# A change to a kernel

A Trainium2 kernel in raw Bass. Each change is traced through the code before it is run; then its result is given, and at the end why.

## The inputs

The reference program's inputs, by name, type and shape:

~~~text
L0_attn_x: float32 [2, 1024, 256]
L0_attn_Wqk: float32 [256, 256]
L0_attn_bqk: float32 [256]
L0_attn_Wv: float32 [256, 256]
L0_attn_bv: float32 [256]
L0_attn_Wu: float32 [256, 256]
L0_attn_bu: float32 [256]
L0_attn_Wo: float32 [256, 256]
L0_attn_bo: float32 [256]
L0_attn_ln_g: float32 [256]
L0_attn_ln_b: float32 [256]
L0_ffn_gate_w: float32 [8, 256]
L0_ffn_w1: float32 [8, 512, 256]
L0_ffn_w2: float32 [8, 256, 512]
L0_ffn_w3: float32 [8, 512, 256]
~~~

## The kernel

This version passes the check below. Parts that the changes do not touch are left out, as marked.

~~~python
import math
from contextlib import ExitStack
import concourse.bass as bass
from concourse import mybir
F32 = mybir.dt.float32
F16 = mybir.dt.float16
I32 = mybir.dt.int32
ALU = mybir.AluOpType
ACT = mybir.ActivationFunctionType
AX = mybir.AxisListType
P = 128
D = 256
KD = D // P
TOKENS = 2048
BATCHES = 2
TT = TOKENS // P
TB = TT // BATCHES
NP = TT // 2
HD = 16
E = 8
I = 512
IC = I // P
TOPK = 2
ST = TOPK * TOKENS // P + E - 1
PADS = ST - TOPK * TOKENS // P
WCOLS = 2 * KD * I + IC * D
W1, W3, W2 = 0, KD * I, 2 * KD * I
ROW = D + 2
AC = E + 4 * D
GATE, WU, WQ, WO = 0, E, E + D, E + 3 * D
SCALE = 64.0
K_SCALE = SCALE
V_SCALE = 2.0 * SCALE
KV_SCALE = 1.0 / K_SCALE
EPS = 1e-5
BIG = 1e30
CH = 4
XM = CH + (TT - CH) // 2
DVE_TURNED = (5, 9, 13)
DVE_LO = 13
POOL_COLS = W2
NEWTON = 3
ROUTE_WORDS = 3 * TT * E + 2 * TOPK * TT * E + 6 * TT + TOPK * TT + E * TT + 5 * E + E * E \
    + ST * (E - 1) + ST + PADS * E + PADS
RSQRT_OPS = 2 + 3 * NEWTON
def build(nc, x, wattn, wexp, params, bias_rows, out):
    ctx = ExitStack()
    with ctx:
        def sb(name, shape, dt=F32):
            return ctx.enter_context(nc.sbuf_tensor(name, shape, dt))
        def psum(name):
            return ctx.enter_context(nc.psum_tensor(name, [P, 512], F32))
        def sem(name):
            return ctx.enter_context(nc.semaphore(name))
        def view(base, start, shape, dt=F32):
            n = 1
            for s in shape:
                n *= s
            words = n if dt != F16 else n // 2
            v = base[:, start:start + words]
            if dt != F32:
                v = v.bitcast(dt)
            if len(shape) == 2:
                v = v.rearrange("p (a b) -> p a b", b=shape[1])
            if len(shape) == 3:
                v = v.rearrange("p (a b c) -> p a b c", b=shape[1], c=shape[2])
            return v
        regions = sb("regions", [P, (E + 2) * WCOLS])
        w16 = regions[:, 0:E * WCOLS].bitcast(F16).rearrange("p (e h c) -> p e h c", e=E, h=2)
        attn32 = view(regions, 9 * WCOLS, [KD * AC])
        wa16 = sb("wa16", [P, 2, KD * AC], F16)
        area = sb("area", [P, TT * D])
# ... lines 73 to 85 left out
        strict = sb("strict", [P, P], F16)
        ones = sb("ones", [P, P], F16)
        kv_mask = sb("kv_mask", [P, P])
        rev = sb("rev", [P, E])
        before = sb("before", [P, E, E])
        step128 = sb("step128", [P, TT])
        tile_no = sb("tile_no", [P, ST])
        pad_no = sb("pad_no", [P, PADS])
        stats = sb("stats", [P, TT, 6])
        mv = sb("mv", [P, TT, 2])
        rstd = sb("rstd", [P, TT])
        m16 = sb("m16", [P, TT, E], F16)
        slot = sb("slot", [P, TOPK, TT], I32)
        gap_in = sb("gap_in", [P, TT])
        gate2 = sb("gate2", [P, TT])
        warm = sb("warm", [P, 1])
        padslot = sb("padslot", [P, PADS], I32)
        tile_expert = sb("tile_expert", [P, ST], I32)
        kv16 = sb("kv16", [P, BATCHES, 2, KD * P], F16)
        kvm = sb("kvm", [P, KD, P])
        log_scale = sb("log_scale", [P, 1])
        newton = sb("newton", [P, 2, TT])
        shift = sb("shift", [P, TT])
        kv32 = [view(area, 512 * r, [2 * D]) for r in range(CH)]
        krow = view(area, 2048, [CH, 2 * D], F16)
        n32 = view(area, 512, [2, D])
        n16 = view(area, 1024, [2, 2 * D], F16)
        yT = view(area, 1536, [KD, 2 * P])
        z32 = view(area, 2048, [KD * 2 * P])
        z16 = view(area, 2560, [2, KD * 2 * P], F16)
        fin = view(area, 3072, [2, D])
        stats2 = view(area, 3584, [2, 6])
        mv2 = view(area, 3600, [2, 2])
        rstd2 = view(area, 3608, [2])
        stage = regions[:, E * WCOLS:(E + 2) * WCOLS]
        xg = [view(stage, 256 * r, [2 * KD, P], F16) for r in range(4)]
        meta = [view(stage, 1024 + 4 * r, [2]) for r in range(4)]
        s32 = [view(stage, 1040 + 512 * r, [I]) for r in range(2)]
        h32 = [view(stage, 2064 + 512 * r, [I]) for r in range(2)]
        h16 = [view(stage, 3088 + 512 * r, [2, I], F16) for r in range(2)]
        ysb = [view(stage, 4112 + 256 * r, [D]) for r in range(2)]
        hT = [view(stage, 4624 + 512 * r, [2 * IC, P], F16) for r in range(2)]
        bank = [psum(f"bank{i}") for i in range(8)]
        ps_gate, ps_route = bank[0], bank[1]
        ps_qv, ps_kv = bank[2:4] + bank[6:8], bank[4:6]
        ps_x, ps_u = ps_qv, bank[0:2]
        ps_a, ps_b = bank[0:2], bank[2:4]
        ps_y = bank[4:6]
        ps_c0, ps_c1 = bank[6], bank[7]
        slots = nc.dram_tensor("slots", [ST * P, ROW], F32, kind="Internal").ap()
        x_first = sem("x_first")
        x_mid = sem("x_mid")
        x_last = sem("x_last")
        attn_loaded = sem("attn_loaded")
        bias_loaded = sem("bias_loaded")
        raw_loaded = [sem(f"raw_loaded{e}") for e in range(E)]
        pool_const = sem("pool_const")
        consts_ready = sem("consts_ready")
        log_scale_set = sem("log_scale_set")
        qv_bias_loaded = sem("qv_bias_loaded")
        bias_hi = sem("bias_hi")
        bias_scaled = sem("bias_scaled")
        bias_lo = sem("bias_lo")
        warm_done = sem("warm_done")
        attn_hi = sem("attn_hi")
        attn_lo = sem("attn_lo")
        w_hi = sem("w_hi")
        w_scaled = sem("w_scaled")
        w_lo_pool = sem("w_lo_pool")
        w_lo_0 = sem("w_lo_0")
        w_lo = sem("w_lo")
        shift_ready = sem("shift_ready")
        st_done = sem("st_done")
        mv_done = sem("mv_done")
        rstd_done = sem("rstd_done")
        xn_ready = sem("xn_ready")
        xh_ready = sem("xh_ready")
        xl_ready = sem("xl_ready")
        xl_dve = sem("xl_dve")
        x_turned = sem("x_turned")
        xT_act = sem("xT_act")
        xT_dve = sem("xT_dve")
        scores_done = sem("scores_done")
        route_step = sem("route_step")
        gap_ready = sem("gap_ready")
        gexp_ready = sem("gexp_ready")
        mask_ready = sem("mask_ready")
        ranks_done = sem("ranks_done")
        gate_ready = sem("gate_ready")
        slot_ready = sem("slot_ready")
        scattered1 = [sem(f"scattered1_{g}") for g in range(TT // CH)]
        pads_scattered = sem("pads_scattered")
        gate2_placed = sem("gate2_placed")
        scattered2 = sem("scattered2")
        base_written = sem("base_written")
        qv_done = sem("qv_done")
        exps_ready = sem("exps_ready")
        kv32_ready = sem("kv32_ready")
        kh_ready = sem("kh_ready")
        kl_ready = sem("kl_ready")
        kT_done = sem("kT_done")
        kv_mm = sem("kv_mm")
        kvm_ready = sem("kvm_ready")
        kv_hi = sem("kv_hi")
        kv_ready = sem("kv_ready")
        xg_loaded = [sem(f"xg_loaded{r}") for r in range(4)]
        meta_loaded = [sem(f"meta_loaded{r}") for r in range(4)]
        hT_done = [sem(f"hT_done{r}") for r in range(2)]
        a_done = sem("a_done")
        b_done = sem("b_done")
        s_ready = sem("s_ready")
        h_ready = sem("h_ready")
# ... lines 198 to 221 left out
        def wait(eng, semaphore, value):
            if not (isinstance(value, int) and value <= 0):
                eng.wait_ge(semaphore, value)
        def is_first(s):
            return isinstance(s, int) and s == 0
        def hold(eng, semaphore, value):
            eng.wait_ge(semaphore, value)
            eng.sem_inc(held, 1)
# ... lines 230 to 234 left out
        STEPS = [(2, NP // BATCHES + 1, 0), (NP // BATCHES + 1, NP + 1, 1)]
        TAIL = range(4 * (NP + 1), ST)
        block = ctx.enter_context(nc.Block())
        @block.sync
        def _(sp):
# ... lines 240 to 246 left out
            def load_expert(e):
                sp.dma_start(regions[:, (e + 2) * WCOLS:(e + 3) * WCOLS], wexp[e]).then_inc(raw_loaded[e], 16)
            for e in range(E - 1):
                load_expert(e)
            sp.wait_ge(attn_lo, 1 + KD)
            load_expert(E - 1)
            def transpose_k(g):
                sp.wait_ge(kl_ready, CH * (g + 1))
                sp.dma_start_transpose(kT[:, CH * g:CH * (g + 1), :, :].rearrange("p t c i -> p (t c) i"),
                                       krow[:, :, :].rearrange("p t d -> p (t d)")).then_inc(kT_done, 16)
# ... lines 257 to 262 left out
            for g in range(TT // CH):
                sp.wait_ge(scattered1[g], 16 * CH)
            sp.wait_ge(pads_scattered, 16 * PADS)
            sp.wait_ge(scattered2, 16 * TT)
            sp.wait_ge(w_lo, E - 2)
            def load_x(t, r, first=False):
                if not first:
                    hold(sp, b_done, t - 3)
                sp.dma_start_transpose(
                    xg[r], slots16[bass.ds(t, 1), :, 0:2 * D].rearrange("a p c -> (a p) c")
                ).then_inc(xg_loaded[r], 16)
            def slot_step(t, r, first=False, more=True):
                r2 = r % 2
                hold(sp, hl_ready, t + 1)
# ... lines 277 to 294 left out
            for t in TAIL:
                slot_step(t, t % 4, more=t + 3 < ST)
            sp.wait_ge(y_added, 16 * ST)
            sp.wait_ge(fin_added, 16 * NP)
        @block.gpsimd
        def _(pool):
# ... lines 301 to 305 left out
            g.memset(padrow[:], 0.0).then_inc(pool_const, 1)
            g.memset(ones[:], 1.0).then_inc(pool_const, 1)
            g.iota(rev[:], pattern=[[-1, E]], base=E, channel_multiplier=0,
                   allow_small_or_imprecise_dtypes=True).then_inc(pool_const, 1)
# ... lines 310 to 339 left out
            for t in range(DVE_LO):
                pool.wait_ge(xh_ready, t + 1)
                g.tensor_tensor(xrow16[:, t, D:2 * D], xn32[:, t, :], xrow16[:, t, 0:D],
                                ALU.subtract).then_inc(xl_ready, 1)
            pool.wait_ge(bias_hi, 1)
            g.tensor_scalar(qv_bias32[:], qv_bias16[:], row_no[:, 0:1], None, ALU.mult).then_inc(bias_lo, 1)
            pool.wait_ge(bias_lo, 1)
            g.tensor_tensor(qv_bias16[:], qv_bias[:], qv_bias32[:], ALU.subtract).then_inc(bias_lo, 1)
            pool.wait_ge(w_scaled, 1)
            g.tensor_tensor(w16[:, 0, 1, 0:POOL_COLS], regions[:, 2 * WCOLS:2 * WCOLS + POOL_COLS],
                            w16[:, 0, 0, 0:POOL_COLS], ALU.subtract).then_inc(w_lo_pool, 1)
            def scatter(index, row):
                return g.indirect_dma_start(slots, bass.IndirectOffsetOnAxis(ap=index, axis=0), row, None)
            pool.wait_ge(slot_ready, 1)
            pool.wait_ge(xl_ready, DVE_LO)
            pool.wait_ge(xl_dve, TT - DVE_LO)
            pool.wait_ge(gate_ready, 2)
            for t in range(TT):
                scatter(slot[:, 0, t:t + 1], xrow[:, t, :]).then_inc(scattered1[t // CH], 16)
            pool.wait_ge(slot_ready, 2)
            for c in range(PADS):
                scatter(padslot[:, c:c + 1], padrow[:]).then_inc(pads_scattered, 16)
# ... lines 362 to 365 left out
            def add_expert(t, r, r2):
                hold(pool, y_ready, t + 1)
                g.indirect_dma_start(out, bass.IndirectOffsetOnAxis(ap=meta[r][:, 0:1].bitcast(I32), axis=0),
                                     ysb[r2], None, compute_op=ALU.add).then_inc(y_added, 16)
                pool.wait_ge(y_added, 16 * (t + 1))
            def add_attention(p):
                hold(pool, fin_ready, p + 1)
                g.dma_start(out_pairs[:, bass.ds(p, 1), :, :].rearrange("p a j d -> p (a j) d"), fin,
                            accum_op=ALU.add).then_inc(fin_added, 16)
                pool.wait_ge(fin_added, 16 * (p + 1))
            def step(s):
                add_expert(4 * s, 0, 0)
                add_expert(4 * s + 1, 1, 1)
                if not is_first(s):
                    add_attention(s - 1)
                add_expert(4 * s + 2, 2, 0)
                add_expert(4 * s + 3, 3, 1)
# ... lines 383 to 391 left out
        def _(act):
# ... lines 393 to 397 left out
            def x_hi(t):
                act.wait_ge(xn_ready, t + 1)
                a.activation(xrow16[:, t, 0:D], xn32[:, t, :], ACT.Copy).then_inc(xh_ready, 1)
            def xT_out(t):
                act.wait_ge(x_turned, t + 1)
                a.activation(xT[:, t, :, :].rearrange("p c i -> p (c i)"), ps_x[t % CH][:],
                             ACT.Copy).then_inc(xT_act, 1)
# ... lines 405 to 411 left out
            act.wait_ge(attn_loaded, 16)
            a.activation(wa16[:, 0, :], attn32, ACT.Copy, scale=SCALE).then_inc(attn_hi, 1)
            x_hi(CH)
            x_hi(CH + 1)
# ... lines 416 to 422 left out
            def raw(e):
                return regions[:, (e + 2) * WCOLS:(e + 3) * WCOLS]
            def hi(e):
                act.wait_ge(raw_loaded[e], 16)
                a.activation(w16[:, e, 0, :], raw(e), ACT.Copy, scale=SCALE).then_inc(w_hi, 1)
            hi(0)
            act.wait_ge(w_hi, 1)
            part = raw(0)[:, 0:POOL_COLS]
            a.activation(part, part, ACT.Copy, scale=SCALE).then_inc(w_scaled, 1)
            act.wait_ge(gap_ready, 1)
            a.activation(gate2[:], gap_in[:], ACT.Exp, scale=1.0 / SCALE).then_inc(gexp_ready, 1)
            hi(1)
            def exps(i, first=False):
                for r in range(CH):
                    t = CH * i + r
                    act.wait_ge(qv_done, t + 1)
                    if not first:
                        act.wait_ge(kl_ready, t + 1 - CH)
                        act.wait_ge(kv_mm, t + 1 - CH)
                    a.activation(kv32[r][:, 0:D], ps_qv[r][:, 0:D], ACT.Exp, bias=log_scale[:, 0:1],
                                 scale=1.0 / SCALE).then_inc(exps_ready, 1)
                    a.activation(kv32[r][:, D:2 * D], ps_qv[r][:, D:2 * D], ACT.Tanh, scale=0.5 / SCALE
                                 ).then_inc(exps_ready, 1)
            def halves(i, tiles=range(CH)):
                if i > 0:
                    act.wait_ge(kT_done, 16 * i)
                for r in tiles:
                    t = CH * i + r
                    act.wait_ge(kv32_ready, 2 * (t + 1))
                    a.activation(krow[:, r, 0:D], kv32[r][:, 0:D], ACT.Copy, bias=-SCALE
                                 ).then_inc(kh_ready, 1)
                    a.activation(kv32[r][:, 0:D], kv32[r][:, 0:D], ACT.Copy, bias=-SCALE
                                 ).then_inc(kh_ready, 1)
            def kv_halves(b):
                act.wait_ge(kvm_ready, 2 * (b + 1))
                a.activation(kv16[:, b, 0, :], kvm[:, :, :].rearrange("p c d -> p (c d)"), ACT.Copy
                             ).then_inc(kv_hi, 1)
            def u_out(p):
                act.wait_ge(u_done, p + 1)
                if p == 0:
                    act.wait_ge(bias_loaded, 32)
                for c in range(KD):
                    a.activation(uT[:, (p * KD + c) * 2 * P:(p * KD + c + 1) * 2 * P],
                                 ps_u[p % 2][:, c * 2 * P:(c + 1) * 2 * P], ACT.Identity,
                                 bias=par[:, 0, c:c + 1], scale=1.0 / SCALE).then_inc(uT_ready, 1)
            exps(0, first=True)
            act.wait_ge(w_lo_pool, 1)
            act.wait_ge(w_lo_0, 1)
            halves(0, range(2))
            hi(2)
            halves(0, range(2, CH))
            u_out(0)
            u_out(1)
            act.wait_ge(w_lo, 1)
            hi(3)
            exps(1)
            act.wait_ge(w_lo, 2)
            hi(4)
            halves(1)
            u_out(2)
            u_out(3)
            act.wait_ge(w_lo, 3)
            hi(5)
            exps(2)
            halves(2)
            kv_halves(0)
            act.wait_ge(w_lo, 4)
            hi(6)
            exps(3)
            u_out(4)
            u_out(5)
            act.wait_ge(w_lo, 5)
            hi(7)
            halves(3)
            u_out(6)
            u_out(7)
            a.activation(warm[:], log_scale[:], ACT.Silu).then_inc(warm_done, 1)
            kv_halves(1)
            def silu(t, r2):
                act.wait_ge(a_done, t + 1)
                wait(act, h_ready, t - 1)
                a.activation(s32[r2], ps_a[r2][:], ACT.Silu, scale=1.0 / SCALE).then_inc(s_ready, 1)
            def h_hi(t, r2, visit2):
                act.wait_ge(h_ready, t + 1)
                wait(act, hT_done[r2], 16 * visit2)
                a.activation(h16[r2][:, 0, :], h32[r2], ACT.Copy).then_inc(hh_ready, 1)
            def y_out(t, r, r2, visit):
                act.wait_ge(y_done, t + 1)
                act.wait_ge(meta_loaded[r], 16 * (visit + 1))
                wait(act, y_added, 16 * (t - 1))
                a.activation(ysb[r2], ps_y[r2][:, 0:D], ACT.Copy, scale=meta[r][:, 1:2]
                             ).then_inc(y_ready, 1)
            def u_gates(p):
                pair = uT[:, bass.ds(p * KD * 2 * P, KD * 2 * P)]
                if is_first(p):
                    act.wait_ge(uT_ready, KD * NP)
                a.activation(pair, pair, ACT.Silu).then_inc(gates_ready, 1)
            def n_hi(p):
                act.wait_ge(n_ready, 2 * (p + 1))
                if is_first(p):
                    act.wait_ge(kT_done, 16 * (TT // CH))
                wait(act, nT_done, p)
                a.activation(n16[:, :, 0:D], n32, ACT.Copy).then_inc(nh_ready, 1)
            def y_norm(p):
                act.wait_ge(nT_done, p + 1)
                wait(act, z_ready, p)
                for c in range(KD):
                    a.activation(yT[:, c, :], ps_c0[:, c * 2 * P:(c + 1) * 2 * P], ACT.Identity,
                                 bias=par[:, 2, c:c + 1], scale=par[:, 1, c:c + 1]).then_inc(yT_ready, 1)
            def z_hi(p):
                act.wait_ge(z_ready, p + 1)
                wait(act, f_done, p)
                a.activation(z16[:, 0, :], z32, ACT.Copy).then_inc(zh_ready, 1)
# ... lines 536 to 565 left out
            for t in TAIL:
                silu(t, t % 2)
                h_hi(t, t % 2, t // 2)
                y_out(t - 2, (t - 2) % 4, t % 2, (t - 2) // 4)
            for t in range(ST - 2, ST):
                y_out(t, t % 4, t % 2, t // 4)
        @block.vector
        def _(dve):
            v = nc.vector
            v.memset(log_scale[:], math.log(SCALE) - 1.0).then_inc(log_scale_set, 1)
            def rsqrt(y, var, ve, sq, eps, done, call):
                n = [RSQRT_OPS * call]
                def link(instruction):
                    n[0] = n[0] + 1
                    instruction.then_inc(done, 1)
                    dve.wait_ge(done, n[0])
# ... lines 582 to 588 left out
            def norm(t0, n, call):
# ... lines 590 to 601 left out
                v.scalar_tensor_tensor(shift[:, t0:t0 + n], mv[:, t0:t0 + n, 0:1].rearrange("p t a -> p (t a)"),
                                       -1.0, rstd[:, t0:t0 + n], ALU.mult, ALU.mult).then_inc(shift_ready, 1)
            def rows(t0, n):
                for t in range(t0, t0 + n):
                    v.tensor_scalar(xn32[:, t, :], area[:, t * D:(t + 1) * D], rstd[:, t:t + 1], shift[:, t:t + 1],
                                    ALU.mult, ALU.add).then_inc(xn_ready, 1)
            def attn_part(chunks, c0, c1):
                def cols(u):
                    return u.rearrange("p (k c) -> p k c", c=AC)[:, chunks, c0:c1]
                v.scalar_tensor_tensor(cols(wa16[:, 1, :]), cols(attn32), SCALE, cols(wa16[:, 0, :]),
                                       ALU.mult, ALU.subtract).then_inc(attn_lo, 1)
            def x_lo_dve(t):
                dve.wait_ge(xh_ready, t + 1)
                v.tensor_tensor(xrow16[:, t, D:2 * D], xn32[:, t, :], xrow16[:, t, 0:D],
                                ALU.subtract).then_inc(xl_dve, 1)
            def xT_out_dve(t):
                dve.wait_ge(x_turned, t + 1)
                v.tensor_copy(xT[:, t, :, :].rearrange("p c i -> p (c i)"), ps_x[t % CH][:]
                              ).then_inc(xT_dve, 1)
# ... lines 621 to 633 left out
            def expert_lo(e):
                dve.wait_ge(w_hi, e + 1)
                v.scalar_tensor_tensor(w16[:, e, 1, :], regions[:, (e + 2) * WCOLS:(e + 3) * WCOLS], SCALE,
                                       w16[:, e, 0, :], ALU.mult, ALU.subtract).then_inc(w_lo, 1)
            def k_map(t):
                r = t % CH
                dve.wait_ge(exps_ready, 2 * t + 2)
                v.scalar_tensor_tensor(kv32[r][:, 0:D], kv32[r][:, 0:D], SCALE, ps_qv[r][:, 0:D],
                                       ALU.min, ALU.max).then_inc(kv32_ready, 1)
            def v_map(t):
                r = t % CH
                dve.wait_ge(exps_ready, 2 * t + 2)
                v.scalar_tensor_tensor(kv32[r][:, D:2 * D], kv32[r][:, D:2 * D], 1.0,
                                       ps_qv[r][:, D:2 * D], ALU.add, ALU.mult).then_inc(kv32_ready, 1)
            def kv_maps(i):
                for t in range(CH * i, CH * (i + 1)):
                    k_map(t)
                    v_map(t)
            at = [TT * D - ROUTE_WORDS]
            def tmp(shape):
                n = 1
                for s in shape:
                    n *= s
                at[0] += n
                return view(area, at[0] - n, shape)
            count = [0]
            def chain(instruction, meanwhile=None, t=0):
                count[0] += 1
                instruction.then_inc(route_step, 1)
                if meanwhile:
                    meanwhile(t)
                dve.wait_ge(route_step, count[0])
# ... lines 666 to 670 left out
            over = tmp([E, TT])
            tiles, base, end, lower, freed = [tmp([E]) for _ in range(5)]
            sums = tmp([E, E])
            expf = tmp([ST, E - 1])
            expn = tmp([ST])
            padf = tmp([PADS, E])
            padn = tmp([PADS])
            def per_tile(u):
                return u.unsqueeze(2).broadcast_to([P, TT, E])
            def per_expert(u):
                return u.unsqueeze(1).broadcast_to([P, TT, E])
            dve.wait_ge(consts_ready, 1)
            dve.wait_ge(scores_done, TT)
            sc = ps_gate[:, 0:TT * E].rearrange("p (t e) -> p t e", e=E)
            chain(v.tensor_reduce(first, sc, AX.X, ALU.max))
            chain(v.tensor_tensor(hit1, sc, per_tile(first), ALU.is_equal))
            chain(v.tensor_tensor(pick, hit1, per_expert(rev[:]), ALU.mult))
            chain(v.tensor_reduce(i1, pick, AX.X, ALU.max))
            chain(v.tensor_tensor(hit1, per_expert(rev[:]), per_tile(i1), ALU.is_equal))
            chain(v.scalar_tensor_tensor(sc2, hit1, -BIG, sc, ALU.mult, ALU.add))
            chain(v.tensor_reduce(second, sc2, AX.X, ALU.max))
            v.tensor_tensor(gap_in[:], second, first, ALU.subtract).then_inc(gap_ready, 1)
            chain(v.tensor_tensor(hit2, sc2, per_tile(second), ALU.is_equal))
            chain(v.tensor_tensor(pick, hit2, per_expert(rev[:]), ALU.mult))
            chain(v.tensor_reduce(i2, pick, AX.X, ALU.max))
            chain(v.tensor_tensor(hit2, per_expert(rev[:]), per_tile(i2), ALU.is_equal))
            v.tensor_tensor(m16[:], hit1, hit2, ALU.add).then_inc(mask_ready, 1)
            dve.wait_ge(w_hi, 1)
            v.scalar_tensor_tensor(w16[:, 0, 1, POOL_COLS:WCOLS],
                                   regions[:, 2 * WCOLS + POOL_COLS:3 * WCOLS], SCALE,
                                   w16[:, 0, 0, POOL_COLS:WCOLS], ALU.mult, ALU.subtract).then_inc(w_lo_0, 1)
            dve.wait_ge(gexp_ready, 1)
            chain(v.tensor_scalar(ge1, gate2[:], SCALE, SCALE, ALU.mult, ALU.add))
            chain(v.reciprocal(gap, ge1))
            v.tensor_copy(xrow[:, :, D + 1:D + 2], gap.unsqueeze(2)).then_inc(gate_ready, 1)
            v.tensor_tensor(gate2[:], gate2[:], gap, ALU.mult).then_inc(gate_ready, 1)
            dve.wait_ge(ranks_done, 1)
            total = ps_route[:, TT * E:TT * E + E]
            chain(v.tensor_tensor(over, total.unsqueeze(2).broadcast_to([P, E, TT]),
                                  step128[:].unsqueeze(1).broadcast_to([P, E, TT]), ALU.is_gt))
            chain(v.tensor_reduce(tiles, over, AX.X, ALU.add))
            chain(v.tensor_tensor(sums, before[:], tiles.unsqueeze(1).broadcast_to([P, E, E]), ALU.mult))
            chain(v.tensor_reduce(base, sums, AX.X, ALU.add))
            chain(v.scalar_tensor_tensor(dest, per_expert(base), float(P),
                                         ps_route[:, 0:TT * E].rearrange("p (t e) -> p t e", e=E),
                                         ALU.mult, ALU.add))
            chain(v.tensor_tensor(part, hits, dest.rearrange("p t e -> p (t e)").unsqueeze(1).broadcast_to(
                [P, TOPK, TT * E]), ALU.mult))
            chain(v.tensor_reduce(slotf.rearrange("p k t -> p (k t)"),
                                  part.rearrange("p k (t e) -> p (k t) e", e=E), AX.X, ALU.add))
            v.tensor_copy(slot[:], slotf).then_inc(slot_ready, 1)
            chain(v.tensor_tensor(sums, before[:], total.unsqueeze(1).broadcast_to([P, E, E]), ALU.mult), k_map, 0)
            chain(v.tensor_reduce(lower, sums, AX.X, ALU.add), v_map, 0)
            chain(v.scalar_tensor_tensor(freed, base, float(P), lower, ALU.mult, ALU.subtract), k_map, 1)
            chain(v.tensor_tensor(padf, pad_no[:].unsqueeze(2).broadcast_to([P, PADS, E]),
                                  freed.unsqueeze(1).broadcast_to([P, PADS, E]), ALU.is_ge), v_map, 1)
            chain(v.tensor_tensor(padf, padf, total.unsqueeze(1).broadcast_to([P, PADS, E]), ALU.mult))
            chain(v.tensor_reduce(padn, padf, AX.X, ALU.add))
            v.tensor_tensor(padslot[:], padn, pad_no[:], ALU.add).then_inc(slot_ready, 1)
            chain(v.tensor_tensor(end, base, tiles, ALU.add))
            chain(v.tensor_tensor(expf, end[:, 0:E - 1].unsqueeze(1).broadcast_to([P, ST, E - 1]),
                                  tile_no[:].unsqueeze(2).broadcast_to([P, ST, E - 1]), ALU.is_le))
            chain(v.tensor_reduce(expn, expf, AX.X, ALU.add))
            v.tensor_copy(tile_expert[:], expn).then_inc(slot_ready, 1)
            def k_lo(i):
                for r in range(CH):
                    t = CH * i + r
                    dve.wait_ge(kh_ready, 2 * (t + 1))
                    v.tensor_tensor(krow[:, r, D:2 * D], kv32[r][:, 0:D], krow[:, r, 0:D],
                                    ALU.subtract).then_inc(kl_ready, 1)
            def kv_blocks(b):
                dve.wait_ge(kv_mm, TB * (b + 1))
                if b > 0:
                    dve.wait_ge(kv_ready, b)
                for c in range(KD):
                    v.tensor_tensor(kvm[:, c, :], ps_kv[c][:, 0:P], kv_mask[:], ALU.mult
                                    ).then_inc(kvm_ready, 1)
            def kv_lo(b):
                dve.wait_ge(kv_hi, b + 1)
                v.tensor_tensor(kv16[:, b, 1, :], kvm[:, :, :].rearrange("p c d -> p (c d)"),
                                kv16[:, b, 0, :], ALU.subtract).then_inc(kv_ready, 1)
            def second_gates(c):
                dve.wait_ge(scattered1[c], 16 * CH)
                v.tensor_copy(xrow[:, CH * c:CH * (c + 1), D + 1:D + 2],
                              gate2[:, CH * c:CH * (c + 1)].unsqueeze(2)).then_inc(gate2_placed, 1)
            for t in range(2, CH):
                k_map(t)
                v_map(t)
            expert_lo(1)
            k_lo(0)
            expert_lo(2)
            kv_maps(1)
            expert_lo(3)
            k_lo(1)
            for c in range(3):
                second_gates(c)
            expert_lo(4)
            second_gates(3)
            kv_maps(2)
            kv_blocks(0)
            expert_lo(5)
            k_lo(2)
            kv_lo(0)
            expert_lo(6)
            kv_maps(3)
            expert_lo(7)
            k_lo(3)
            kv_blocks(1)
            kv_lo(1)
            def h_mul(t, r2):
                dve.wait_ge(b_done, t + 1)
                dve.wait_ge(s_ready, t + 1)
                wait(dve, hh_ready, t - 1)
                v.scalar_tensor_tensor(h32[r2], ps_b[r2][:], 1.0 / SCALE, s32[r2],
                                       ALU.mult, ALU.mult).then_inc(h_ready, 1)
            def h_lo(t, r2):
                dve.wait_ge(hh_ready, t + 1)
                v.tensor_tensor(h16[r2][:, 1, :], h32[r2], h16[r2][:, 0, :], ALU.subtract
                                ).then_inc(hl_ready, 1)
            def center(p):
                dve.wait_ge(o_done, p + 1)
                if is_first(p):
                    dve.wait_ge(kT_done, 16 * (TT // CH))
# ... lines 794 to 801 left out
                for j in range(2):
                    v.tensor_scalar(n32[:, j, :], ps_c1[:, j * D:(j + 1) * D], mv2[:, j, 0:1],
                                    rstd2[:, j:j + 1], ALU.subtract, ALU.mult).then_inc(n_ready, 1)
            def n_lo(p):
                dve.wait_ge(nh_ready, p + 1)
                v.tensor_tensor(n16[:, :, D:2 * D], n32, n16[:, :, 0:D], ALU.subtract
                                ).then_inc(nl_ready, 1)
            def z_mul(p):
                dve.wait_ge(yT_ready, 2 * (p + 1))
                dve.wait_ge(gates_ready, p + 1)
                v.tensor_tensor(z32, yT[:, :, :].rearrange("p c t -> p (c t)"),
                                uT[:, bass.ds(p * KD * 2 * P, KD * 2 * P)], ALU.mult).then_inc(z_ready, 1)
            def z_lo(p):
                dve.wait_ge(zh_ready, p + 1)
                v.tensor_tensor(z16[:, 1, :], z32, z16[:, 0, :], ALU.subtract).then_inc(zl_ready, 1)
            def finish(p):
                dve.wait_ge(f_done, p + 1)
                wait(dve, fin_added, 16 * p)
                v.scalar_tensor_tensor(fin, ps_c1[:, :].rearrange("p (j d) -> p j d", d=D), 1.0 / SCALE,
                                       o_bias[:].unsqueeze(1).broadcast_to([P, 2, D]),
                                       ALU.mult, ALU.add).then_inc(fin_ready, 1)
            def step(s, b):
                t = 4 * s
# ... lines 825 to 852 left out
        def _(pe):
            mm = nc.tensor.matmul
            PASSES = ((0, 0), (0, 1), (1, 0))
            def turn_x(t):
                if t < DVE_LO:
                    pe.wait_ge(xl_ready, t + 1)
                else:
                    pe.wait_ge(xl_dve, t + 1 - DVE_LO)
                if t >= CH:
                    wait_xT(t - CH)
                for c in range(2 * KD):
                    last = mm(ps_x[t % CH][:, c * P:(c + 1) * P], xrow16[:, t, c * P:(c + 1) * P], ident[:],
                              start=True, stop=True)
                last.then_inc(x_turned, 1)
            def wait_xT(t):
                if t in DVE_TURNED:
                    pe.wait_ge(xT_dve, DVE_TURNED.index(t) + 1)
                else:
                    pe.wait_ge(xT_act, t + 1 - sum(u < t for u in DVE_TURNED))
            def score(t):
                wait_xT(t)
                for k in range(KD):
                    for n, (w, d) in enumerate(PASSES):
                        last = mm(ps_gate[:, t * E:(t + 1) * E], xT[:, t, KD * d + k, :],
                                  wa16[:, w, k * AC + GATE:k * AC + GATE + E],
                                  start=(k == 0 and n == 0), stop=(k == KD - 1 and n == 2))
                last.then_inc(scores_done, 1)
            pe.wait_ge(consts_ready, 1)
            for t in range(TT):
                turn_x(t)
                if t == CH + 2:
                    pe.wait_ge(attn_lo, 1)
                if t >= CH + 2:
                    score(t - CH - 2)
            for t in range(TT - CH - 2, TT):
                score(t)
            def qv(t):
                r = t % CH
                wait(pe, kv32_ready, 2 * (t + 1 - CH))
                mm(ps_qv[r][:], ones[0:2, :], qv_bias16[:], start=True, stop=False)
                for k in range(KD):
                    for n, (w, d) in enumerate(PASSES):
                        last = mm(ps_qv[r][:], xT[:, t, KD * d + k, :],
                                  wa16[:, w, k * AC + WQ:k * AC + WQ + 2 * D],
                                  start=False, stop=(k == KD - 1 and n == 2))
                last.then_inc(qv_done, 1)
            pe.wait_ge(attn_lo, 1 + KD)
            pe.wait_ge(bias_lo, 2)
            qv(0)
            qv(1)
            pe.wait_ge(mask_ready, 1)
            mm(ps_route[:, 0:TT * E], strict[:], m16[:, :, :].rearrange("p t e -> p (t e)"),
               start=True, stop=False)
            for s in range(1, TT):
                mm(ps_route[:, s * E:TT * E], ones[:], m16[:, 0:TT - s, :].rearrange("p t e -> p (t e)"),
                   start=False, stop=(s == TT - 1))
            for s in range(TT):
                last = mm(ps_route[:, TT * E:TT * E + E], ones[:], m16[:, s, :],
                          start=(s == 0), stop=(s == TT - 1))
            last.then_inc(ranks_done, 1)
            def kv(t):
                r = t % CH
                start, stop = t % TB == 0, t % TB == TB - 1
                pe.wait_ge(kh_ready, 2 * (t + 1))
                pe.wait_ge(kv32_ready, 2 * (t + 1))
                if t == TB:
                    pe.wait_ge(kvm_ready, KD)
                for c in range(KD):
                    last = mm(ps_kv[c][:, 0:P], kv32[r][:, c * P:(c + 1) * P],
                              kv32[r][:, D + c * P:D + (c + 1) * P], start=start, stop=stop,
                              skip_group_check=True)
                last.then_inc(kv_mm, 1)
            for t in range(2, CH):
                qv(t)
            def u_proj(p):
                if p == 1:
                    pe.wait_ge(slot_ready, 3)
                if p >= 2:
                    pe.wait_ge(uT_ready, 2 * (p - 1))
                for c in range(KD):
                    for k in range(KD):
                        at = k * AC + WU + c * P
                        for n, (w, d) in enumerate(PASSES):
                            last = mm(ps_u[p % 2][:, c * 2 * P:(c + 1) * 2 * P].rearrange("p (j i) -> p j i", j=2),
                                      wa16[:, w, at:at + P], xT[:, 2 * p:2 * p + 2, KD * d + k, :],
                                      start=(k == 0 and n == 0), stop=(k == KD - 1 and n == 2))
                last.then_inc(u_done, 1)
            u_proj(0)
            qv(CH)
            qv(CH + 1)
            u_proj(1)
            for g in range(TT // CH):
                for t in range(CH * g, CH * (g + 1)):
                    if 2 <= t < TT - CH:
                        qv(t + CH)
                    kv(t)
                if g + 1 < TT // CH:
                    u_proj(2 * g + 2)
                    u_proj(2 * g + 3)
            def expert_of(t):
                return pe.value_load(tile_expert[0:1, bass.ds(t, 1)], min_val=0, max_val=E - 1)
            def hidden(t, r, r2, visit):
                e = expert_of(t)
                pe.wait_ge(xg_loaded[r], 16 * (visit + 1))
                for bank_, col, done, taken in ((ps_a[r2], W1, a_done, s_ready), (ps_b[r2], W3, b_done, h_ready)):
                    wait(pe, taken, t - 1)
                    for k in range(KD):
                        at = col + k * I
                        for n, (w, d) in enumerate(PASSES):
                            last = mm(bank_[:], xg[r][:, KD * d + k, :],
                                      w16[:, bass.ds(e, 1), w, at:at + I].rearrange("p a c -> p (a c)"),
                                      start=(k == 0 and n == 0), stop=(k == KD - 1 and n == 2))
                    last.then_inc(done, 1)
            def down(t, r2, visit2):
                e = expert_of(t)
                pe.wait_ge(hT_done[r2], 16 * (visit2 + 1))
                wait(pe, y_ready, t - 1)
                for c in range(IC):
                    at = W2 + c * D
                    for n, (w, d) in enumerate(PASSES):
                        last = mm(ps_y[r2][:, 0:D], hT[r2][:, IC * d + c, :],
                                  w16[:, bass.ds(e, 1), w, at:at + D].rearrange("p a c -> p (a c)"),
                                  start=(c == 0 and n == 0), stop=(c == IC - 1 and n == 2))
                last.then_inc(y_done, 1)
            def q_kv(p, b):
                wait(pe, fin_ready, p)
                for j in range(2):
                    for c in range(KD):
                        for n, (w, d) in enumerate(PASSES):
                            last = mm(ps_c1[:, j * D + c * P:j * D + (c + 1) * P],
                                      kT[:, bass.ds(2 * p + j, 1), KD * d + c, :].rearrange("p a i -> p (a i)"),
                                      kv16[:, b, w, c * P:(c + 1) * P],
                                      start=(n == 0), stop=(n == 2))
                last.then_inc(o_done, 1)
            def turn(p):
                pe.wait_ge(nl_ready, p + 1)
                wait(pe, yT_ready, 2 * p)
                for c in range(KD):
                    for j in range(2):
                        for w in range(2):
                            last = mm(ps_c0[:, c * 2 * P + j * P:c * 2 * P + (j + 1) * P],
                                      n16[:, j, w * D + c * P:w * D + (c + 1) * P], ident[:],
                                      start=(w == 0), stop=(w == 1))
                last.then_inc(nT_done, 1)
            def project(p):
                pe.wait_ge(zl_ready, p + 1)
                for j in range(2):
                    for c in range(KD):
                        at = c * AC + WO
                        for n, (w, d) in enumerate(PASSES):
                            last = mm(ps_c1[:, j * D:(j + 1) * D],
                                      z16[:, d, c * 2 * P + j * P:c * 2 * P + (j + 1) * P],
                                      wa16[:, w, at:at + D],
                                      start=(c == 0 and n == 0), stop=(c == KD - 1 and n == 2))
                last.then_inc(f_done, 1)
            def step(s, b):
                t = 4 * s
# ... lines 1010 to 1026 left out
                if p is not None:
                    project(p)
            pe.wait_ge(slot_ready, 3)
            pe.wait_ge(w_lo_pool, 1)
            pe.wait_ge(w_lo_0, 1)
            pe.wait_ge(w_lo, E - 1)
            pe.wait_ge(uT_ready, 2 * NP)
# ... lines 1034 to 1043 left out
def kernel(**inputs):
# ... lines 1045 to 1047 left out
    def get(name):
        return np.ascontiguousarray(inputs["L0_" + name])
# ... lines 1050 to 1053 left out
    def chunks(w):
        e, k, m = w.shape
        return w.reshape(e, k // P, P, m).transpose(0, 2, 1, 3).reshape(e, P, k // P * m)
# ... lines 1057 to 1064 left out
    args = [nc.dram_tensor(n, a.shape, mybir.dt.from_np(a.dtype), kind="ExternalInput").ap()
            for n, a in arrays.items()]
    out = nc.dram_tensor("out", (TOKENS + P, D), F32, kind="ExternalOutput").ap()
# ... lines 1068 to 1071 left out
~~~

## The check

Each version is built for the chip and then run in the instruction-level simulator with its race detector on. The run must end, and the outputs must be finite and agree with the reference within bounds. A version can fail by a data race, a semaphore race, a deadlock, NaN or inf, wrong values, a read of memory that it has not written, or a refusal by the build. The simulator fills memory that was never written with NaN and refuses most reads of bytes that still belong to an earlier tile.

## Change 1, to the kernel above

~~~diff
--- before.py
+++ after.py
@@ -38,7 +38,7 @@
 XM = CH + (TT - CH) // 2
 DVE_TURNED = (5, 9, 13)
 DVE_LO = 13
-POOL_COLS = W2
+POOL_COLS = W2 * 3 // 4
 NEWTON = 3
 ROUTE_WORDS = 3 * TT * E + 2 * TOPK * TT * E + 6 * TT + TOPK * TT + E * TT + 5 * E + E * E \
     + ST * (E - 1) + ST + PADS * E + PADS
@@ -126,7 +126,7 @@
         ysb = [view(stage, 4112 + 256 * r, [D]) for r in range(2)]
         hT = [view(stage, 4624 + 512 * r, [2 * IC, P], F16) for r in range(2)]
         bank = [psum(f"bank{i}") for i in range(8)]
-        ps_gate, ps_route = bank[0], bank[1]
+        ps_gate, ps_route, ps_total = bank[0], bank[1], bank[4]
         ps_qv, ps_kv = bank[2:4] + bank[6:8], bank[4:6]
         ps_x, ps_u = ps_qv, bank[0:2]
         ps_a, ps_b = bank[0:2], bank[2:4]
@@ -170,6 +170,7 @@
         gap_ready = sem("gap_ready")
         gexp_ready = sem("gexp_ready")
         mask_ready = sem("mask_ready")
+        totals_done = sem("totals_done")
         ranks_done = sem("ranks_done")
         gate_ready = sem("gate_ready")
         slot_ready = sem("slot_ready")
@@ -466,9 +467,9 @@
                                  ps_u[p % 2][:, c * 2 * P:(c + 1) * 2 * P], ACT.Identity,
                                  bias=par[:, 0, c:c + 1], scale=1.0 / SCALE).then_inc(uT_ready, 1)
             exps(0, first=True)
+            halves(0, range(2))
             act.wait_ge(w_lo_pool, 1)
             act.wait_ge(w_lo_0, 1)
-            halves(0, range(2))
             hi(2)
             halves(0, range(2, CH))
             u_out(0)
@@ -695,22 +696,25 @@
             chain(v.tensor_reduce(i2, pick, AX.X, ALU.max))
             chain(v.tensor_tensor(hit2, per_expert(rev[:]), per_tile(i2), ALU.is_equal))
             v.tensor_tensor(m16[:], hit1, hit2, ALU.add).then_inc(mask_ready, 1)
-            dve.wait_ge(w_hi, 1)
-            v.scalar_tensor_tensor(w16[:, 0, 1, POOL_COLS:WCOLS],
-                                   regions[:, 2 * WCOLS + POOL_COLS:3 * WCOLS], SCALE,
-                                   w16[:, 0, 0, POOL_COLS:WCOLS], ALU.mult, ALU.subtract).then_inc(w_lo_0, 1)
+            def first_expert_rest(_):
+                dve.wait_ge(w_hi, 1)
+                v.scalar_tensor_tensor(w16[:, 0, 1, POOL_COLS:WCOLS],
+                                       regions[:, 2 * WCOLS + POOL_COLS:3 * WCOLS], SCALE,
+                                       w16[:, 0, 0, POOL_COLS:WCOLS], ALU.mult, ALU.subtract
+                                       ).then_inc(w_lo_0, 1)
             dve.wait_ge(gexp_ready, 1)
             chain(v.tensor_scalar(ge1, gate2[:], SCALE, SCALE, ALU.mult, ALU.add))
             chain(v.reciprocal(gap, ge1))
             v.tensor_copy(xrow[:, :, D + 1:D + 2], gap.unsqueeze(2)).then_inc(gate_ready, 1)
             v.tensor_tensor(gate2[:], gate2[:], gap, ALU.mult).then_inc(gate_ready, 1)
-            dve.wait_ge(ranks_done, 1)
-            total = ps_route[:, TT * E:TT * E + E]
+            dve.wait_ge(totals_done, 1)
+            total = ps_total[:, 0:E]
             chain(v.tensor_tensor(over, total.unsqueeze(2).broadcast_to([P, E, TT]),
                                   step128[:].unsqueeze(1).broadcast_to([P, E, TT]), ALU.is_gt))
             chain(v.tensor_reduce(tiles, over, AX.X, ALU.add))
             chain(v.tensor_tensor(sums, before[:], tiles.unsqueeze(1).broadcast_to([P, E, E]), ALU.mult))
             chain(v.tensor_reduce(base, sums, AX.X, ALU.add))
+            dve.wait_ge(ranks_done, 1)
             chain(v.scalar_tensor_tensor(dest, per_expert(base), float(P),
                                          ps_route[:, 0:TT * E].rearrange("p (t e) -> p t e", e=E),
                                          ALU.mult, ALU.add))
@@ -724,13 +728,14 @@
             chain(v.scalar_tensor_tensor(freed, base, float(P), lower, ALU.mult, ALU.subtract), k_map, 1)
             chain(v.tensor_tensor(padf, pad_no[:].unsqueeze(2).broadcast_to([P, PADS, E]),
                                   freed.unsqueeze(1).broadcast_to([P, PADS, E]), ALU.is_ge), v_map, 1)
-            chain(v.tensor_tensor(padf, padf, total.unsqueeze(1).broadcast_to([P, PADS, E]), ALU.mult))
+            chain(v.tensor_tensor(padf, padf, total.unsqueeze(1).broadcast_to([P, PADS, E]), ALU.mult),
+                  first_expert_rest)
             chain(v.tensor_reduce(padn, padf, AX.X, ALU.add))
             v.tensor_tensor(padslot[:], padn, pad_no[:], ALU.add).then_inc(slot_ready, 1)
-            chain(v.tensor_tensor(end, base, tiles, ALU.add))
+            chain(v.tensor_tensor(end, base, tiles, ALU.add), k_map, 2)
             chain(v.tensor_tensor(expf, end[:, 0:E - 1].unsqueeze(1).broadcast_to([P, ST, E - 1]),
-                                  tile_no[:].unsqueeze(2).broadcast_to([P, ST, E - 1]), ALU.is_le))
-            chain(v.tensor_reduce(expn, expf, AX.X, ALU.add))
+                                  tile_no[:].unsqueeze(2).broadcast_to([P, ST, E - 1]), ALU.is_le), v_map, 2)
+            chain(v.tensor_reduce(expn, expf, AX.X, ALU.add), k_map, 3)
             v.tensor_copy(tile_expert[:], expn).then_inc(slot_ready, 1)
             def k_lo(i):
                 for r in range(CH):
@@ -753,9 +758,7 @@
                 dve.wait_ge(scattered1[c], 16 * CH)
                 v.tensor_copy(xrow[:, CH * c:CH * (c + 1), D + 1:D + 2],
                               gate2[:, CH * c:CH * (c + 1)].unsqueeze(2)).then_inc(gate2_placed, 1)
-            for t in range(2, CH):
-                k_map(t)
-                v_map(t)
+            v_map(3)
             expert_lo(1)
             k_lo(0)
             expert_lo(2)
@@ -765,8 +768,8 @@
             for c in range(3):
                 second_gates(c)
             expert_lo(4)
+            kv_maps(2)
             second_gates(3)
-            kv_maps(2)
             kv_blocks(0)
             expert_lo(5)
             k_lo(2)
@@ -901,14 +904,15 @@
             qv(0)
             qv(1)
             pe.wait_ge(mask_ready, 1)
+            for s in range(TT):
+                last = mm(ps_total[:, 0:E], ones[:], m16[:, s, :],
+                          start=(s == 0), stop=(s == TT - 1))
+            last.then_inc(totals_done, 1)
             mm(ps_route[:, 0:TT * E], strict[:], m16[:, :, :].rearrange("p t e -> p (t e)"),
                start=True, stop=False)
             for s in range(1, TT):
-                mm(ps_route[:, s * E:TT * E], ones[:], m16[:, 0:TT - s, :].rearrange("p t e -> p (t e)"),
-                   start=False, stop=(s == TT - 1))
-            for s in range(TT):
-                last = mm(ps_route[:, TT * E:TT * E + E], ones[:], m16[:, s, :],
-                          start=(s == 0), stop=(s == TT - 1))
+                last = mm(ps_route[:, s * E:TT * E], ones[:], m16[:, 0:TT - s, :].rearrange("p t e -> p (t e)"),
+                          start=False, stop=(s == TT - 1))
             last.then_inc(ranks_done, 1)
             def kv(t):
                 r = t % CH
@@ -926,7 +930,7 @@
                 qv(t)
             def u_proj(p):
                 if p == 1:
-                    pe.wait_ge(slot_ready, 3)
+                    pe.wait_ge(slot_ready, 2)
                 if p >= 2:
                     pe.wait_ge(uT_ready, 2 * (p - 1))
                 for c in range(KD):
~~~

### Trace

1. Hunks in order.
 - `POOL_COLS` goes from `W2` = 2048 to 1536. This moves the split of expert 0's low half between Pool and Vector.
 - `ps_total` = `bank[4]` is a new name for the bank that is also `ps_kv[0]` and later `ps_y[0]`.
 - `totals_done` is one new semaphore.
 - Scalar: `halves(0, range(2))` moves ahead of the waits on `w_lo_pool` and `w_lo_0`.
 - Vector: expert 0's rest becomes `first_expert_rest`, run behind the `padf` multiply. `total` is read from bank 4 after `totals_done`, and the `ranks_done` wait moves down to `dest`.
 - Vector: `k_map(2)`, `v_map(2)` and `k_map(3)` move into the last three chains, and `v_map(3)` follows. `kv_maps(2)` goes ahead of `second_gates(3)`.
 - TensorE: the totals come first, into bank 4; the rank group then ends with `ranks_done`. `u_proj(1)` waits for `slot_ready` 2 instead of 3.

2. Split of expert 0. Does any column get the wrong scale or no writer? Pool writes low columns 0:1536 from raw data that Scalar scaled in place (`part = raw(0)[:, 0:POOL_COLS]`). Vector writes 1536:3072 from unscaled raw data times `SCALE`. The ranges are disjoint and cover `WCOLS` = 2·2·512 + 4·256 = 3072. Scalar scales only after `act.wait_ge(w_hi, 1)`, so `hi(0)` read clean data. Vector also waits for `w_hi` 1. All columns are covered.

3. Raw expert 0 lies at regions 2·WCOLS, where `hi(2)` writes `w16[:, 2]`. Does the later `first_expert_rest` still read before that? Both waits, on `w_lo_pool` and `w_lo_0`, stand directly before `hi(2)`; only `halves(0, range(2))` has left their shadow. That order is kept.

4. Bank 4 contents. The totals group runs s = 0..15 with `start` at 0 and `stop` at 15, columns 0:8. `totals_done` sits on the last matmul, and the Trainium skill's TensorE page says matmuls complete in program order, so value 1 means all sixteen have landed. Vector reads `total` in `over`, `sums` and `padf`, all after `dve.wait_ge(totals_done, 1)`. Each takes one PSUM input beside an SBUF one, which is legal.

5. Could `kv(0)` overwrite or collide in bank 4 while `total` is still being read? `kv(0)` waits for `kh_ready` 2 and `kv32_ready` 2. Those can be met early, because `k_map(0)` and `v_map(0)` run behind the second `sums` and `lower`, before the `padf` multiply, and `halves` no longer waits for `w_lo_0`. These two waits alone do not protect it. But TensorE first goes through `u_proj(0)`, `qv(4)`, `qv(5)`, `u_proj(1)`, and `u_proj(1)` has `pe.wait_ge(slot_ready, 2)`. Increment 2 is on the `padslot` add, issued after the chain wait on the `padf` multiply, the last reader. That closes it.

6. Is `slot_ready` 2 enough for bank 1, which `u_proj(1)` writes? The only readers of `ps_route` are now `dest`, chained before `slot_ready` 1. Of the routing steps, those after increment 2 (`end`, `expf`, `expn`) read SBUF only. `tile_expert` needs 3, and `pe.wait_ge(slot_ready, 3)` still precedes the expert steps. Bank 0 for `u_proj(0)`: the last reader of `sc` is `sc2`, before `mask_ready`, on which TensorE waited.

7. Rank group: `start` covers columns 0:128, then s = 1..15 accumulate at s·8:128, `stop` at 15. `last` is now assigned inside this loop, so `ranks_done` falls on the s = 15 matmul. `dest` waits for it. While the ranks are written in bank 1, Vector reads bank 4, so the PSUM collision rule of bank and quadrant is not touched.

8. Scratch overlap. `krow` is area words 2048:3072. `ROUTE_WORDS` = 384+512+96+32+128+40+64+273+39+56+7 = 1631, so the scratch starts at 4096−1631 = 2465. `halves(0, range(2))` writes high halves 2048:2176 and 2304:2432, both below 2465. It may run beside any routing instruction.

9. `halves` for r = 2 and 3 writes 2560:2688 and 2816:2944, inside the scratch. Row 2 needs `kv32_ready` 6, now reached at `v_map(2)`, behind `expf`. What is still live then? Counting back from 4096: `padn` 4089, `padf` 4033, `expn` 3994, `expf` 3721, `sums` 3657, the five [E] tiles 3617, `over` 3489. All live scratch is above 3072. The earlier tiles (allocations partly left out) had their last reader, at the latest the `slot` copy, on Vector ahead of `v_map(2)`. `k_lo(0)`, which writes 2432:2560 and the other low halves, is issued after the chains. No live word is hit.

10. Counts of `kv32_ready`: the order is still k0 v0 k1 v1 k2 v2 k3 v3, all on Vector. `qv(4)` needs 2, `qv(5)` 4, `qv(6)` 6, `qv(7)` 8, each naming the tile whose bank is overwritten. `qv(6)` to bank 6 follows `k_map(2)` and `v_map(2)`. Row 3 of `halves` needs 8, after `v_map(3)`.

11. Deadlock. `k_map(2)` waits for `exps_ready` 6 and `k_map(3)` for 8. Scalar's `exps(0)` needs `qv_done` 3 and 4; `qv(2)` and `qv(3)` follow the rank matmuls and skip the non-positive wait. Scalar ahead of it needs only `gap_ready` and loads. `halves(0, range(2))` needs `kv32_ready` 4, reached before `first_expert_rest` with no Scalar step after `exps(0)`. `first_expert_rest` needs only `w_hi` 1. `hi(2)` then gets `w_lo_0`, and Pool's part precedes its `slot_ready` wait. No cycle.

12. `kv_maps(2)` before `second_gates(3)`: it needs `exps(2)`, hence `w_lo` 3, `qv_done` 12, `kl_ready` 8 and `kv_mm` 8. `expert_lo(3)` and `k_lo(1)` are earlier on Vector; `kv(4..7)` needs `halves(1)`, after `w_lo` 2. None of the printed lines waits for the last `gate2_placed`. The gate order c = 0..3 is unchanged and touches `xrow` and `gate2` only.

13. `meanwhile(t)` calls `first_expert_rest(0)`, whose parameter `_` takes it. The chain wait follows, and `count` is unaffected by `w_lo_0`. The left-out `step`, `slot_step` and `center` are not altered.

14. Weighing: no fault was found. The riskiest new access is `total` in bank 4 shared with `kv(0)`; it is closed by `pe.wait_ge(slot_ready, 2)` in `u_proj(1)`, ahead of `kv(0)` on the same queue. Some aliasing in left-out declarations remains unseen. The forecast is a pass.

Verdict before the run: it passes the check (chance of passing: 90 in 100).

### Result

The version passed the check.

## Why change 1 passed

A near version failed with a data race:

~~~text
PsumBankConflict: PSUM bank conflict (core 0): DVE READ(bank1) and the earlier PE WRITE(bank1) both use PSUM bank 1, partitions 0-31, and nothing orders them: the earlier instruction is PE instruction #206 and engine DVE is only synchronized with PE instructions through #190.
Prior Instruction I-2184 :  PE Matmult out=[dt.float32@bank1_set+120:[[512, 128], [1, 8]]] in=[dt.float16@m16_set:[[128, 128], [1, 8]], dt.float16@ones_set:[[128, 128], [1, 128]]] start_tensor_calc=False stop_tensor_calc=True tile_size=(128, 128) tile_position=(0, 0)  update:S[ranks_done]++1
[cut]
~~~

From that version to this one:

~~~diff
--- before.py
+++ after.py
@@ -127,5 +127,5 @@
         hT = [view(stage, 4624 + 512 * r, [2 * IC, P], F16) for r in range(2)]
         bank = [psum(f"bank{i}") for i in range(8)]
-        ps_gate, ps_route = bank[0], bank[1]
+        ps_gate, ps_route, ps_total = bank[0], bank[1], bank[4]
         ps_qv, ps_kv = bank[2:4] + bank[6:8], bank[4:6]
         ps_x, ps_u = ps_qv, bank[0:2]
@@ -468,7 +468,7 @@
                                  bias=par[:, 0, c:c + 1], scale=1.0 / SCALE).then_inc(uT_ready, 1)
             exps(0, first=True)
+            halves(0, range(2))
             act.wait_ge(w_lo_pool, 1)
             act.wait_ge(w_lo_0, 1)
-            halves(0, range(2))
             hi(2)
             halves(0, range(2, CH))
@@ -709,5 +709,5 @@
             v.tensor_tensor(gate2[:], gate2[:], gap, ALU.mult).then_inc(gate_ready, 1)
             dve.wait_ge(totals_done, 1)
-            total = ps_route[:, TT * E:TT * E + E]
+            total = ps_total[:, 0:E]
             chain(v.tensor_tensor(over, total.unsqueeze(2).broadcast_to([P, E, TT]),
                                   step128[:].unsqueeze(1).broadcast_to([P, E, TT]), ALU.is_gt))
@@ -906,5 +906,5 @@
             pe.wait_ge(mask_ready, 1)
             for s in range(TT):
-                last = mm(ps_route[:, TT * E:TT * E + E], ones[:], m16[:, s, :],
+                last = mm(ps_total[:, 0:E], ones[:], m16[:, s, :],
                           start=(s == 0), stop=(s == TT - 1))
             last.then_inc(totals_done, 1)
~~~

The most fragile point is Vector's early read of the totals while TensorE goes on to the ranks. After `totals_done`, TensorE writes `ps_route` in bank 1 and Vector reads `ps_total`, `bank[4]`. `dve.wait_ge(ranks_done, 1)` still stands before `dest`, the first read of `ps_route`.

The near version kept `total = ps_route[:, TT * E:TT * E + E]`. Its message names bank 1, partitions 0-31, with PE instruction #206 updating `ranks_done` and Vector synchronized only through #190. The sixteen rank matmuls after the totals fit that gap. The part of the message shown does not name the Vector instruction; it is likely the `over` read. Disjoint columns do not help: the rule, in the message and on the Trainium skill's PSUM page, goes by bank and quadrant. In the earlier passing kernel one wait on `ranks_done` covered both groups.

Bank 4 is also `ps_kv[0]`. `kv(0)` follows `u_proj(1)` on TensorE, whose `pe.wait_ge(slot_ready, 2)` is met only by an increment issued after the chain wait on the `padf` multiply, the last reader of `total`. A version without that wait: not run.

On a chip. No chip run of this version is shown, and a pass in the simulator leaves that open.

The trace in hindsight. The forecast was right. Step 7 decided it, with bank 1 written while bank 4 is read; step 5 closed the reuse of bank 4. The near run confirms the rule that step 7 used.

Step 11 is false in "needs only `gap_ready` and loads": the printed Scalar code ahead of `exps(0)` also waits on `xn_ready` in `x_hi` and on `w_hi`. Neither makes a cycle. Recounted and right: 1631 route words, scratch start 2465, the addresses back to 3489, and the `kv32_ready` values 2, 4, 6, 8.

Step 9 rested partly on left-out allocations, and step 12 on printed lines only for `gate2_placed`. The pass settles both for the simulator.

To carry over. When a consumer's wait is moved to an earlier matmul group, check that the groups still being written lie in another PSUM bank than the one it reads, since other columns of the bank still conflict. Then find the line that holds back the next writer of the bank borrowed.
